# Gated cross-attention block followed by a routed eight-expert gated feed-forward

A Trainium2 kernel in raw Bass, and a series of changes to it. Each change is traced through the code, then its result is given.

The kernel handles 8,192 tokens as 16 chunks of 512, each chunk being four units of 128. Every engine walks the same software pipeline: step `s` projects chunk `s`, takes score maxima of chunk `s - 1`, attends for chunk `s - 2` and forms gate logits for chunk `s - 3`, with steps 4 to 13 in a hardware loop. The two `XC` buffers carry incoming chunks and are also used, in gate steps, for a copy of finished rows that the tensor engine transposes. After the steps, each row is scattered to a DRAM record in expert order, and 72 tiles of 128 records pass through the expert feed-forward and are scattered to the output. All ordering between engines is by hand-placed semaphore increments and waits, and the eight PSUM banks are shared among the stages.

## The inputs

The reference program's inputs, by name, type and shape:

~~~text
x: float32 [128, 64, 128]
ctx_1024: float32 [128, 64, 128]
g_xattn: float32 [1]
g_ffn: float32 [1]
L0_xattn_W_q: float32 [128, 128]
L0_xattn_b_q: float32 [128]
L0_xattn_W_k: float32 [128, 128]
L0_xattn_b_k: float32 [128]
L0_xattn_W_v: float32 [128, 128]
L0_xattn_b_v: float32 [128]
L0_xattn_W_o: float32 [128, 128]
L0_xattn_b_o: float32 [128]
L0_ffn_w_red: float32 [128, 16]
L0_ffn_wg: float32 [8, 16]
L0_ffn_W1: float32 [8, 128, 256]
L0_ffn_b1: float32 [8, 256]
L0_ffn_W2: float32 [8, 256, 128]
L0_ffn_b2: float32 [8, 128]
~~~

## The kernel

This version passes the check below. Parts that the changes do not touch are left out, as marked.

~~~python
from contextlib import ExitStack
import concourse.bass as bass
from concourse import mybir
ALU = mybir.AluOpType
ACT = mybir.ActivationFunctionType
F32 = mybir.dt.float32
BF16 = mybir.dt.bfloat16
U32 = mybir.dt.uint32
I32 = mybir.dt.int32
AX_X = mybir.AxisListType.X
P = 128
D = 128
H = 16
DK = D // H
S = 64
B = 128
N = B * S
UNIT = P
CU = 4
CT = CU * UNIT
NC_ = N // CT
NU = N // UNIT
GH = 8
G = H // GH
HR = P // GH
CJ = 4
EPS = 1e-5
ISC = float(DK) ** -0.5
NE = 8
GD = 16
HID = 256
HH = HID // P
NT = N // P + NE
RW = D + 4
R_RSTD, R_MEAN, R_GATE, R_ID = D, D + 1, D + 2, D + 3
NB = 8
def gated_block(nc, x, ctx_in, g_xattn, g_ffn, W_q, b_q, W_k, b_k, W_v, b_v, W_o, b_o, w_red, wg, W1, b1, W2, b2, out):
    es = ExitStack()
    with es:
        def sb(name, shape, dt=F32):
            return es.enter_context(nc.sbuf_tensor(name, shape, dt))
        def pb(name, shape, dt=F32):
            return es.enter_context(nc.psum_tensor(name, shape, dt))
        def sem(name):
            return es.enter_context(nc.semaphore(name))
        x_t = x.rearrange("(t two) s d -> (two s) t d", two=2)
        c_t = ctx_in.rearrange("(t two) s d -> (two s) t d", two=2)
        out_rows = out.rearrange("b s d -> (b s) d")
        records = nc.dram_tensor("records", [NT * P, RW], F32, kind="Internal").ap()
        ident = sb("ident", [P, P])
        w16 = sb("w16", [P, 2, G, GH, HR])
        wv = sb("wv", [P, D])
        wo = sb("wo", [P, 2, CJ, D])
# ... lines 54 to 80 left out
        XR = sb("XR", [P, NU, RW])
        X = XR[:, :, 0:D]
        XC = [sb(f"XC{i}", [P, CU, D]) for i in range(2)]
        C = [sb(f"C{i}", [P, CU, D]) for i in range(2)]
# ... lines 85 to 92 left out
        wmean = sb("wmean", [GD, 2])
        lg = sb("lg", [P, NU, NE])
        xn = sb("xn", [P, CU, D])
        xT = sb("xT", [P, CT])
        cT = sb("cT", [P, CT])
        Q16 = [sb(f"Q16{i}", [P, G, CT]) for i in range(2)]
        qb = sb("qb", [P, G, CT], BF16)
        kT = [sb(f"kT{i}", [P, G, CT]) for i in range(2)]
        kb = sb("kb", [P, G, CT], BF16)
        Kd = [sb(f"Kd{i}", [P, G, GH, CT], BF16) for i in range(2)]
        Qd = [sb(f"Qd{i}", [P, G, GH, CT]) for i in range(2)]
        V = [sb(f"V{i}", [P, CU, H, 32]) for i in range(2)]
        mx = sb("mx", [P, CU, G, GH, HR])
        PT = [sb(f"PT{i}", [P, H, S]) for i in range(2)]
        rec = sb("rec", [P, CJ * S])
        OT = [sb(f"OT{i}", [P, CJ, S]) for i in range(2)]
        ex, ky, ta, _ = (V[0][:, i].rearrange("p h r -> p (h r)").rearrange("p (u e) -> p u e", e=NE) for i in range(CU))
        tb, pf, tot, cmpb = (V[1][:, i].rearrange("p h r -> p (h r)").rearrange("p (u e) -> p u e", e=NE) for i in range(CU))
        wq, wk, bo, b1s = (PT[0][:, 2 * i:2 * i + 2, :].rearrange("p h q -> p (h q)") for i in range(4))
        b1s = b1s[0:NE * HH, :]
        tile_i, token = eid, pos[:, :].bitcast(I32)
        brow = PT[1][0:1, 0:2 * P // 32, :].rearrange("p h q -> p (h q)").rearrange("p (i g h r) -> p i g h r", i=2, g=G, h=GH)
        small = PT[0][:, :, :].rearrange("p h q -> p (h q)")
        kd0 = Kd[0][:, :, :, :].rearrange("p g h t -> p (g h t)").bitcast(F32)
        kd1 = Kd[1][:, :, :, :].rearrange("p g h t -> p (g h t)").bitcast(F32)
        w1 = kd0[:, 0:NE * HID].rearrange("p (e h) -> p e h", e=NE)
        w2 = kd0[:, NE * HID:2 * NE * HID].rearrange("p (e m c) -> p e m c", e=NE, m=HH)
        b2r = kd1[:, 0:NE * D].rearrange("p (e c) -> p e c", e=NE)
        qd0 = Qd[0][:, :, :, :].rearrange("p g h t -> p (g h t)")
        rr = [qd0[:, RW * i:RW * i + RW] for i in range(NB)]
        at = RW * NB
        fo = [qd0[:, at + D * i:at + D * i + D] for i in range(NB)]
        at += D * NB
        ft, fx, fxT = ([qd0[:, at + D * (2 * k + i):at + D * (2 * k + i) + D] for i in range(2)] for k in range(3))
        at += 6 * D
        w1s = [qd0[:, at + HID * i:at + HID * i + HID] for i in range(2)]
        at += 2 * HID
        fh = [qd0[:, at + HID * i:at + HID * i + HID].rearrange("p (m t) -> p m t", m=HH) for i in range(2)]
        cmpt = Qd[1][:, 0, 0:2, :].rearrange("p a b -> p (a b)")[:, 0:NT * NE].rearrange("p (t e) -> p t e", e=NE)
        oh = (Qd[1][:, 1, 0, :].bitcast(BF16))[:, 0:NU * NE].rearrange("p (u e) -> p u e", e=NE)
        s2p = [pb(f"s2p{i}", [P, 512]) for i in range(2)]
        s1p = [pb(f"s1p{i}", [P, 512]) for i in range(2)]
        pvp = pb("pvp", [P, 512])
        m0 = pb("m0", [P, 512])
        m1 = pb("m1", [P, 512])
        m2 = pb("m2", [P, 512])
        w_in = sem("w_in")
        memset_done = sem("memset_done")
        x_in = [sem(f"x_in{i}") for i in range(2)]
        c_in = [sem(f"c_in{i}") for i in range(2)]
        kd_in = [sem(f"kd_in{i}") for i in range(2)]
# ... lines 144 to 174 left out
        rec_ok = sem("rec_ok")
        ot_ok = sem("ot_ok")
        o_ps = sem("o_ps")
        x1_ok = sem("x1_ok")
        hm_ok = sem("hm_ok")
        fill_ok = sem("fill_ok")
        passed = sem("passed")
        we_in = sem("we_in")
        nrm_ok = sem("nrm_ok")
        wgn_ok = sem("wgn_ok")
        wgT_ok = sem("wgT_ok")
        wc_ok = sem("wc_ok")
        chain = sem("chain")
        pchain = sem("pchain")
        gs1 = sem("gs1")
        g_stat = sem("g_stat")
        g_rstd = sem("g_rstd")
        g_xn = sem("g_xn")
        g_cp = sem("g_cp")
        g_pay = sem("g_pay")
        g_tr = sem("g_tr")
        g_xT = sem("g_xT")
        g_lg = sem("g_lg")
        g_lgv = sem("g_lgv")
        diff_ok = sem("diff_ok")
        ex_ok = sem("ex_ok")
        oh_ok = sem("oh_ok")
        cnt_ps = sem("cnt_ps")
        pos_ok = sem("pos_ok")
        eid_ok = sem("eid_ok")
# ... lines 205 to 217 left out
        NW = 5 + 2 * CJ + 3 + 4
        def steps(eng, step):
            def at(s):
                step(s, s % 2, s < NC_, 1 <= s <= NC_, 2 <= s <= NC_ + 1, s >= 3)
            for s in range(4):
                at(s)
            with eng.Fori(2, NC_ // 2 - 1, 1) as i:
                for p in range(2):
                    step(2 * i + p, p, True, True, True, True)
            for s in range(NC_ - 2, NC_ + 3):
                at(s)
        def settle(eng):
            eng.sem_inc(passed, 1)
        def kd_count(s, p):
            return 256 * ((s + 1) // 2) if isinstance(s, int) else 128 * (s + p)
        def tiles(eng, step):
            for k in range(NB):
                step(k, k, min(k, 2), True)
            with eng.Fori(1, NT // NB, 1) as i:
                for q in range(NB):
                    step(NB * i + q, q, 2, True)
            for k in range(NT, NT + 2):
                step(k, k % NB, 3 if k > NT else 2, False)
        block = es.enter_context(nc.Block())
        @block.sync
        def _(sp):
# ... lines 244 to 247 left out
            for i, b_ in enumerate((b_q, b_k)):
                sp.dma_start(brow[:, i, :, :, 0:DK], b_.rearrange("(o g h d) -> o g h d", o=1, g=G, h=GH)).then_inc(w_in, 16)
            for b in range(2):
                for j in range(CJ):
# ... lines 252 to 255 left out
            sp.dma_start(gx[:, :], g_xattn.rearrange("(o n) -> o n", o=1).to_broadcast([P, 1])).then_inc(w_in, 16)
            sp.dma_start(gf[:, :], g_ffn.rearrange("(o n) -> o n", o=1).to_broadcast([P, 1])).then_inc(w_in, 16)
            sp.dma_start(wred[:, :], w_red).then_inc(w_in, 16)
            sp.dma_start(wgs[:, :], wg).then_inc(w_in, 16)
            sp.dma_start(b1s[:, :], b1.rearrange("e (m p) -> (e m) p", m=HH)).then_inc(w_in, 16)
            for c in range(2):
                sp.dma_start(XC[c][:, :, :], x_t[:, CU * c:CU * c + CU]).then_inc(x_in[c], 16)
                sp.dma_start(C[c][:, :, :], c_t[:, CU * c:CU * c + CU]).then_inc(c_in[c], 16)
            def step(s, p, proj, peak, attend, gate):
                if not isinstance(s, int) or s + 2 < NC_:
                    sp.wait_ge(cT_ps, s + 1)
                    cu = bass.ds(CU * (s + 2), CU)
                    sp.dma_start(C[p][:, :, :], c_t[:, cu]).then_inc(c_in[p], 16)
                if proj:
                    if isinstance(s, int) and s == 0:
                        sp.wait_ge(memset_done, 2)
                    if not isinstance(s, int) or s >= 2:
                        sp.wait_ge(s1_ps, 2 * CU * (s - 1))
                    sp.wait_ge(kb_ok, 2 * s + 2)
                    for g in range(G):
                        for h in range(GH):
                            r = slice(HR * h, HR * h + DK)
                            sp.dma_start(Kd[p][r, g, h, :], kb[r, g, :]).then_inc(kd_in[p], 16)
                if not isinstance(s, int) or s + 2 < NC_:
                    if gate:
                        sp.wait_ge(g_tr, s - 2)
                    else:
                        sp.wait_ge(xb_ok, s + 1)
                    sp.dma_start(XC[p][:, :, :], x_t[:, cu]).then_inc(x_in[p], 16)
            steps(sp, step)
            sp.wait_ge(s1_ps, 2 * NU)
            sp.dma_start(w1[:, :, :], W1.rearrange("e c h -> c e h")).then_inc(we_in, 16)
            for e in range(NE):
                sp.dma_start(w2[:, e], W2.rearrange("e (m p) c -> e p m c", m=HH)[e]).then_inc(we_in, 16)
            sp.dma_start(kd1[:, 0:NE * D],
                         b2.rearrange("(o e) c -> o (e c)", o=1).to_broadcast([P, NE * D])).then_inc(we_in, 16)
            sp.wait_ge(rec_out, 16 * NU)
            sp.wait_ge(g_lgv, NC_)
            def load(i, q):
                if not isinstance(i, int):
                    sp.wait_ge(scat[q], (i - q) * (16 // NB))
                sp.dma_start(rr[q], records[bass.ds(P * i, P), :]).then_inc(r_in[q], 16)
# ... lines 298 to 305 left out
        def _(pool):
            nc.gpsimd.memset(brow[:, :, :, :, :], 0.0).then_inc(pool_step, 1)
            nc.gpsimd.memset(one[:, :], 1.0)
            nc.gpsimd.memset(mhalf[:, :], -0.5)
            nc.gpsimd.memset(wo[:, :, :, :], 0.0)
            pool.wait_ge(pool_step, 1)
            nc.gpsimd.memset(brow[:, 1, :, :, DK:DK + 1], 1.0).then_inc(memset_done, 1)
            nc.gpsimd.memset(ident[:, :], 0.0).then_inc(pool_step, 1)
            pool.wait_ge(pool_step, 2)
            nc.gpsimd.affine_select(out=ident[:, :], in_=ident[:, :], compare_op=ALU.not_equal, fill=1.0, base=0,
                                    pattern=[[-1, P]], channel_multiplier=1).then_inc(setup_p, 1)
# ... lines 317 to 321 left out
            nc.gpsimd.memset(hmask[:, :], 1.0).then_inc(hm_ok, 1)
            pool.wait_ge(hm_ok, 1)
            nc.gpsimd.affine_select(out=hmask[:, :], in_=hmask[:, :], compare_op=ALU.is_ge, fill=0.0, base=0,
                                    pattern=[[-HR, GH]], channel_multiplier=1).then_inc(hm_ok, 1)
            pool.wait_ge(hm_ok, 2)
            nc.gpsimd.affine_select(out=hmask[:, :], in_=hmask[:, :], compare_op=ALU.is_ge, fill=0.0, base=HR - 1,
                                    pattern=[[HR, GH]], channel_multiplier=-1).then_inc(hm_ok, 1)
            nc.gpsimd.memset(tri[:, :], 1.0)
            nc.gpsimd.memset(ones[:, :], 1.0)
# ... lines 331 to 334 left out
            nc.gpsimd.iota(token[:, :], pattern=[[P, NU]], base=0, channel_multiplier=1).then_inc(pchain, 1)
            pool.wait_ge(pchain, 1)
            nc.gpsimd.affine_select(out=tri[:, :], in_=tri[:, :], compare_op=ALU.is_gt, fill=0.0, base=0,
                                    pattern=[[1, P]], channel_multiplier=-1)
            nc.gpsimd.tensor_copy(tile_no[:, :], tile_i[:, :])
            nc.gpsimd.tensor_copy(XR[:, :, R_ID].bitcast(I32), token[:, :])
            nc.gpsimd.memset(blank[:, R_ID:R_ID + 1].bitcast(I32), N).then_inc(pchain, 1)
            pool.wait_ge(pchain, 2)
            pool.dma_start(records.rearrange("(t p) w -> p t w", p=P),
                           blank[:, :].rearrange("p (o w) -> p o w", o=1).to_broadcast([P, NT, RW])).then_inc(fill_ok, 16)
            pool.wait_ge(nrm_ok, 1)
            nc.gpsimd.tensor_tensor(nrm[:, 1:2], nrm[:, 0:1], nrm[:, 3:4], ALU.pow).then_inc(nrm_ok, 1)
            pool.wait_ge(setup_a, 1)
            pool.wait_ge(w_in, 16 * NW)
            nc.gpsimd.tensor_scalar(tgbo[:, :], bo[:, :], tg[:, 0:1], None, ALU.mult).then_inc(pool_step, 1)
            pool.wait_ge(pool_step, 3)
            def norm(c, p):
                pool.wait_ge(stats, c + 1)
                nc.gpsimd.tensor_tensor(rstd[:, :], ve[:, :], mhalf[:, :], ALU.pow).then_inc(rstd_ok, 1)
                pool.wait_ge(rstd_ok, c + 1)
                if not isinstance(c, int) or c >= 1:
                    pool.wait_ge(xT_ps, c)
                settle(pool)
                for u in range(CU):
# ... lines 359 to 361 left out
                for u in range(CU):
                    i = nc.gpsimd.tensor_tensor(X[:, bass.ds(CU * c + u, 1), :].rearrange("p o d -> p (o d)"),
                                                XC[p][:, u, :], tgbo[:, :], ALU.add)
                i.then_inc(xb_ok, 1)
            norm(0, 0)
            def gate_norm(c):
                pool.wait_ge(g_stat, c + 1)
                nc.gpsimd.tensor_tensor(grstd[:, :], gve[:, :], mhalf[:, :], ALU.pow).then_inc(g_rstd, 1)
                pool.wait_ge(g_rstd, c + 1)
                settle(pool)
                nc.gpsimd.tensor_copy(XR[:, bass.ds(CU * c, CU), R_MEAN], gmv[:, :, 0])
                nc.gpsimd.tensor_copy(XR[:, bass.ds(CU * c, CU), R_RSTD], grstd[:, :]).then_inc(g_pay, 1)
            def step(s, p, proj, peak, attend, gate):
                if gate:
                    if proj:
                        pool.wait_ge(xb_ok, s + 1)
                    else:
                        pool.wait_ge(g_tr, s - 4)
                    pool.wait_ge(x1_ok, CU * (s - 2))
                    settle(pool)
                    nc.gpsimd.tensor_copy(XC[p][:, :, :], X[:, bass.ds(CU * (s - 3), CU), :]).then_inc(g_cp, 1)
                    gate_norm(s - 3)
                if proj and (not isinstance(s, int) or s + 1 < NC_):
                    norm(s + 1, 1 - p)
            steps(pool, step)
            pool.wait_ge(fill_ok, 16)
            pool.wait_ge(pos_ok, 1)
            pool.wait_ge(gate_ok, 1)
            for u in range(NU):
                nc.gpsimd.indirect_dma_start(out=records, out_offset=bass.IndirectOffsetOnAxis(ap=pos[:, u:u + 1], axis=0),
                                             in_=XR[:, u, :], in_offset=None).then_inc(rec_out, 16)
            def scatter(i, q):
                pool.wait_ge(f_out, i + 1)
                settle(pool)
                nc.gpsimd.indirect_dma_start(
                    out=out_rows, out_offset=bass.IndirectOffsetOnAxis(ap=rr[q][:, R_ID:R_ID + 1].bitcast(U32), axis=0),
                    in_=fo[q], in_offset=None, bounds_check=N - 1, oob_is_err=False).then_inc(scat[q], 16)
            def tstep(k, q, head, tail):
                if head >= 2:
                    scatter(k - 2, (q + NB - 2) % NB)
            tiles(pool, tstep)
        @block.scalar
        def _(act):
            act.wait_ge(w_in, 16 * NW)
            nc.scalar.activation(tg[:, :], gx[:, :], ACT.Tanh).then_inc(setup_a, 1)
            act.wait_ge(setup_t, 1)
            nc.scalar.mul(b16[:, 0, :], m0[:, 0:G], ISC).then_inc(setup_a, 1)
            nc.scalar.activation(b16[:, 1, :], m0[:, G:2 * G], ACT.Copy).then_inc(setup_a, 1)
            act.wait_ge(setup_a, 3)
            nc.scalar.activation(tgf[:, :], gf[:, :], ACT.Tanh).then_inc(setup_a, 1)
            def exp(s, u):
                c = s - 2
                for g in range(G):
                    act.wait_ge(s2_ps, 2 * CU * c + 2 * u + g + 1)
                    if u < 2:
                        if not isinstance(s, int) or s >= 3:
                            act.wait_ge(pv_ps, CU * c + u - 1)
                    else:
                        act.wait_ge(pv_ps, CU * c + u - 1)
                    nc.scalar.activation(PT[u % 2][:, GH * g:GH * g + GH, :], s2p[g][:, :].rearrange("p (h q) -> p h q", h=GH),
                                         ACT.Exp).then_inc(pt_ok, 1)
            def step(s, p, proj, peak, attend, gate):
                if proj:
                    act.wait_ge(xT_ps, s + 1)
                    if not isinstance(s, int) or s >= 4:
                        act.wait_ge(g_lg, s - 3)
                    nc.scalar.activation(xT[:, :], m0[:, :], ACT.Copy).then_inc(xT_sb, 1)
                    act.wait_ge(cT_ps, s + 1)
                    nc.scalar.activation(cT[:, :], m1[:, :], ACT.Copy).then_inc(cT_sb, 1)
                if attend:
                    exp(s, 0)
                if proj:
                    if not isinstance(s, int) or s >= 1:
                        act.wait_ge(kd_in[1 - p], kd_count(s, p))
                    for g, m in enumerate((m0, m1)):
                        act.wait_ge(k_ps, 2 * s + g + 1)
                        nc.scalar.activation(kb[:, g, :], m[:, :], ACT.Identity, bias=b16[:, 1, g:g + 1]).then_inc(kb_ok, 1)
                if attend:
                    for u in range(1, CU):
                        exp(s, u)
                if proj:
                    for g, m in enumerate((m0, m1)):
                        nc.scalar.activation(kT[p][:, g, :], m[:, :], ACT.Identity, bias=b16[:, 1, g:g + 1]).then_inc(k_sb, 1)
                if peak:
                    if isinstance(s, int) and s == 1:
                        act.wait_ge(hm_ok, 3)
                    act.wait_ge(qm_ok, 2 * s)
                    for h in range(GH):
                        a = nc.scalar.activation(Qd[1 - p][:, 1, h, :], Q16[1 - p][:, 1, :], ACT.Copy, scale=hmask[:, h:h + 1])
                    a.then_inc(qd_a, 1)
                if proj:
                    for g, m in enumerate(s1p):
                        act.wait_ge(q_ps, 2 * s + g + 1)
                        nc.scalar.activation(Q16[p][:, g, :], m[:, :], ACT.Identity, bias=b16[:, 0, g:g + 1],
                                             scale=ISC).then_inc(q_sb, 1)
                if gate:
                    act.wait_ge(g_tr, s - 2)
                    nc.scalar.activation(xT[:, :], m1[:, :], ACT.Copy).then_inc(g_xT, 1)
            steps(act, step)
            act.wait_ge(diff_ok, 1)
            nc.scalar.activation(ex, lg[:, :, :], ACT.Exp).then_inc(ex_ok, 1)
            act.wait_ge(eid_ok, 1)
            def tstep(k, q, head, tail):
                if head >= 1 and (tail or k == NT):
                    i, p = k - 1, 1 - q % 2
                    e = act.value_load(eid[0:1, bass.ds(i, 1)], min_val=0, max_val=NE - 1)
                    act.wait_ge(f_h, i + 1)
                    if not isinstance(i, int) or i >= 2:
                        act.wait_ge(f_o, i - 1)
                    for m in range(HH):
                        a = nc.scalar.activation(fh[p][:, m, :], s1p[p][:, P * m:P * m + P], ACT.Gelu,
                                                 bias=b1c[:, bass.ds(e, 1), m])
                    a.then_inc(f_g, 1)
            tiles(act, tstep)
        @block.vector
        def _(dve):
# ... lines 478 to 484 left out
            nc.vector.tensor_copy(w16[:, 0, :, :, 0:DK], wq[:, :].rearrange("p (g h d) -> p g h d", g=G, h=GH))
            nc.vector.tensor_copy(w16[:, 1, :, :, 0:DK], wk[:, :].rearrange("p (g h d) -> p g h d", g=G, h=GH)).then_inc(setup_v, 1)
            def stat(c, p):
                dve.wait_ge(x_in[p], 16 * (c // 2) + 16 if isinstance(c, int) else 8 * (c - p) + 16)
                if not isinstance(c, int) or c >= 1:
                    dve.wait_ge(xn_ok, c)
                for u in range(CU):
                    i = nc.vector.bn_stats(st[:, u, :], XC[p][:, u, :])
                i.then_inc(stat_step, 1)
                dve.wait_ge(stat_step, 2 * c + 1)
                settle(dve)
                for u in range(CU):
                    i = nc.vector.bn_aggr(mv[:, u, :], st[:, u, :])
                i.then_inc(stat_step, 1)
                dve.wait_ge(stat_step, 2 * c + 2)
                nc.vector.tensor_scalar_add(ve[:, :], mv[:, :, 1], EPS).then_inc(stats, 1)
            def peak_of(s, u):
                for g in range(G):
                    dve.wait_ge(s1_ps, 2 * CU * (s - 1) + 2 * u + g + 1)
                    if u == 0 and g == 0 and (not isinstance(s, int) or s >= 2):
                        dve.wait_ge(mT_ps, 2 * s - 2)
                    nc.vector.tensor_reduce(mx[:, u, g, :, DK], s1p[g][:, :].rearrange("p (h k) -> p h k", h=GH),
                                            AX_X, ALU.max).then_inc(mx_ok, 1)
            def norm_of(s, u):
                n = CU * (s - 2) + u
                dve.wait_ge(pv_ps, n + 1)
                nc.vector.reciprocal(rec[:, :], pvp[:, CJ * S:2 * CJ * S]).then_inc(rec_ok, 1)
                dve.wait_ge(rec_ok, n + 1)
                if u >= 2 or not isinstance(s, int) or s >= 3:
                    dve.wait_ge(o_ps, n - 1)
                nc.vector.tensor_tensor(OT[u % 2][:, :, :].rearrange("p g q -> p (g q)"), pvp[:, 0:CJ * S], rec[:, :],
                                        ALU.mult).then_inc(ot_ok, 1)
            def x1_of(s, u):
                n = CU * (s - 2) + u
                dve.wait_ge(o_ps, n + 1)
                dve.wait_ge(xb_ok, s - 1)
                xu = X[:, bass.ds(n, 1), :].rearrange("p o d -> p (o d)")
                nc.vector.scalar_tensor_tensor(out=xu, in0=m2[:, 0:D], scalar=tg[:, 0:1], in1=xu,
                                               op0=ALU.mult, op1=ALU.add).then_inc(x1_ok, 1)
            vc = [0]
            def link(i):
                vc[0] += 1
                i.then_inc(chain, 1)
                dve.wait_ge(chain, vc[0])
# ... lines 529 to 541 left out
            dve.wait_ge(setup_t, 3)
            nc.vector.tensor_copy(wgT[:, :], m2[0:GD, 0:NE]).then_inc(wgT_ok, 1)
            dve.wait_ge(setup_t, 4)
            nc.vector.tensor_copy(wc[:, :], pvp[:, 0:NE]).then_inc(wc_ok, 1)
            def gate_stat(c):
                dve.wait_ge(x1_ok, CU * c + CU)
                if not isinstance(c, int) or c >= 1:
                    dve.wait_ge(g_pay, c)
                settle(dve)
                for u in range(CU):
                    i = nc.vector.bn_stats(gst[:, u, :], X[:, bass.ds(CU * c + u, 1), :].rearrange("p o d -> p (o d)"))
                i.then_inc(gs1, 1)
                dve.wait_ge(gs1, 2 * c + 1)
                settle(dve)
                for u in range(CU):
                    i = nc.vector.bn_aggr(gmv[:, u, :], gst[:, u, :])
                i.then_inc(gs1, 1)
                dve.wait_ge(gs1, 2 * c + 2)
                nc.vector.tensor_scalar_add(gve[:, :], gmv[:, :, 1], EPS).then_inc(g_stat, 1)
            def gate_keep(c):
                dve.wait_ge(g_lg, c + 1)
                dve.wait_ge(g_pay, c + 1)
                cu = bass.ds(CU * c, CU)
                nc.vector.tensor_tensor(lg[:, cu, :], pvp[:, 0:CU * NE].rearrange("p (u e) -> p u e", e=NE),
                                        XR[:, cu, R_RSTD:R_RSTD + 1].to_broadcast([P, CU, NE]), ALU.mult).then_inc(g_lgv, 1)
            stat(0, 0)
            def step(s, p, proj, peak, attend, gate):
                if peak:
                    peak_of(s, 0)
                if attend:
                    norm_of(s, 0)
                if gate:
                    gate_stat(s - 3)
                if peak:
                    peak_of(s, 1)
                if attend:
                    norm_of(s, 1)
                    x1_of(s, 0)
                if peak:
                    peak_of(s, 2)
                    peak_of(s, 3)
                if proj and (not isinstance(s, int) or s + 1 < NC_):
                    stat(s + 1, 1 - p)
                if attend:
                    norm_of(s, 2)
                    x1_of(s, 1)
                if peak:
                    for g, m in enumerate(s1p):
                        dve.wait_ge(mT_ps, 2 * (s - 1) + g + 1)
                        nc.vector.tensor_tensor(Q16[1 - p][:, g, :], Q16[1 - p][:, g, :], m[:, :],
                                                ALU.subtract).then_inc(qm_ok, 1)
                    dve.wait_ge(qm_ok, 2 * s - 1)
                    if isinstance(s, int) and s == 1:
                        dve.wait_ge(hm_ok, 3)
                    for h in range(GH):
                        i = nc.vector.tensor_scalar(Qd[1 - p][:, 0, h, :], Q16[1 - p][:, 0, :], hmask[:, h:h + 1], None, ALU.mult)
                    i.then_inc(qd_v, 1)
                if attend:
                    norm_of(s, 3)
                    x1_of(s, 2)
                if proj:
                    for g in range(G):
                        dve.wait_ge(q_sb, 2 * s + g + 1)
                        i = nc.vector.tensor_copy(qb[:, g, :], Q16[p][:, g, :])
                    i.then_inc(qb_ok, 1)
                if attend:
                    x1_of(s, 3)
                if proj:
                    dve.wait_ge(v_ps, s + 1)
                    if isinstance(s, int) and s < 2:
                        dve.wait_ge(setup_p, 2)
                    for b in range(2):
                        r = slice(S * b, S * b + S)
                        i = nc.vector.tensor_tensor(
                            V[p][r, :, :, HR * b:HR * b + DK],
                            m0[r, :].rearrange("p (u h d) -> p u h d", u=CU, h=H),
                            bv[r, :].rearrange("p (o h d) -> p o h d", o=1, h=H).to_broadcast([S, CU, H, DK]), ALU.add)
                    i.then_inc(v_sb, 1)
                if gate:
                    gate_keep(s - 3)
            steps(dve, step)
            dve.wait_ge(g_lgv, NC_)
            def col(a, n=1):
                return small[:, a * NU:a * NU + n * NU]
            def wide(ap):
                return ap.rearrange("p (u o) -> p u o", o=1).to_broadcast([P, NU, NE])
            def per_expert(ap):
                return ap.rearrange("p (o e) -> p o e", o=1).to_broadcast([P, NU, NE])
            link(nc.vector.tensor_reduce(col(0), lg[:, :, :], AX_X, ALU.max))
            nc.vector.tensor_tensor(lg[:, :, :], lg[:, :, :], wide(col(0)), ALU.subtract).then_inc(diff_ok, 1)
            dve.wait_ge(ex_ok, 1)
            nc.vector.tensor_reduce(col(1), ex, AX_X, ALU.add)
# ... lines 634 to 640 left out
            link(nc.vector.tensor_reduce(col(5), ky, AX_X, ALU.max))
            nc.vector.tensor_tensor(oh[:, :, :], ky, wide(col(5)), ALU.is_equal).then_inc(oh_ok, 1)
            dve.wait_ge(cnt_ps, 2)
            nc.vector.tensor_copy(tot, m1[:, :].rearrange("p (u e) -> p u e", e=NE))
# ... lines 645 to 676 left out
            def ft_norm(i, q):
                p = q % 2
                if isinstance(i, int):
                    dve.wait_ge(r_in[q], 16 * (i // NB) + 16)
                else:
                    dve.wait_ge(r_in[q], (i - q) * (16 // NB) + 16)
                if not isinstance(i, int) or i >= 2:
                    dve.wait_ge(f_tr, i - 1)
                nc.vector.tensor_scalar(fx[p], rr[q][:, 0:D], rr[q][:, R_MEAN:R_MEAN + 1], rr[q][:, R_RSTD:R_RSTD + 1],
                                        ALU.subtract, ALU.mult).then_inc(f_xn, 1)
            def ft_copy(i, q):
                p = q % 2
                dve.wait_ge(f_tr, i + 1)
                if not isinstance(i, int) or i >= 2:
                    dve.wait_ge(f_h, i - 1)
                nc.vector.tensor_copy(fxT[p], s2p[p][:, 0:P]).then_inc(f_xT, 1)
            def stage(i, q):
                p = q % 2
                e = dve.value_load(eid[0:1, bass.ds(i, 1)], min_val=0, max_val=NE - 1)
                if not isinstance(i, int) or i >= 2:
                    dve.wait_ge(f_h, i - 1)
                nc.vector.tensor_copy(w1s[p], w1[:, bass.ds(e, 1), :].rearrange("p o h -> p (o h)")).then_inc(f_w, 1)
            def ft_out(i, q):
                p = q % 2
                e = dve.value_load(eid[0:1, bass.ds(i, 1)], min_val=0, max_val=NE - 1)
                dve.wait_ge(f_o, i + 1)
                nc.vector.tensor_tensor(ft[p], (m0, m1)[p][:, 0:D], b2r[:, bass.ds(e, 1), :].rearrange("p o c -> p (o c)"),
                                        ALU.add).then_inc(f_t, 1)
                dve.wait_ge(f_t, i + 1)
                if not isinstance(i, int) or i >= NB:
                    dve.wait_ge(scat[q], (i - q) * (16 // NB))
                nc.vector.scalar_tensor_tensor(out=fo[q], in0=ft[p], scalar=rr[q][:, R_GATE:R_GATE + 1],
                                               in1=rr[q][:, 0:D], op0=ALU.mult, op1=ALU.add).then_inc(f_out, 1)
# ... lines 710 to 730 left out
        def _(pe):
# ... lines 732 to 737 left out
            nc.tensor.transpose(s1p[0][:, 0:NE * HH], b1s[:, :], ident[0:NE * HH, 0:NE * HH])
            nc.tensor.transpose(m1[0:GD, 0:P], wred[:, :], ident[:, :]).then_inc(setup_t, 1)
            pe.wait_ge(wgn_ok, 1)
            nc.tensor.transpose(m2[0:GD, 0:NE], wgn[:, :], ident[0:NE, 0:NE]).then_inc(setup_t, 1)
            pe.wait_ge(wgT_ok, 2)
            nc.tensor.matmul(pvp[:, 0:NE], wredT[:, :], wgT[:, :], start=True, stop=True).then_inc(setup_t, 1)
            pe.wait_ge(wc_ok, 1)
            pe.wait_ge(setup_a, 3)
            pe.wait_ge(setup_v, 3)
            def scores2(s, u, p):
                for g in range(G):
                    n = 2 * CU * (s - 2) + 2 * u + g
                    if u or not isinstance(s, int) or s >= 3:
                        pe.wait_ge(pt_ok, n - 1)
                    if u == 0:
                        pe.wait_ge(qd_a if g else qd_v, s - 1)
                    for b in range(2):
                        t = slice(UNIT * u + S * b, UNIT * u + S * b + S)
                        i = nc.tensor.matmul(s2p[g][S * b:S * b + S, :].rearrange("p (h q) -> p h q", h=GH),
                                             kT[p][:, g, t], Qd[p][:, g, :, t], start=True, stop=True)
                    i.then_inc(s2_ps, 1)
            def scores1(s, u, p):
                for g in range(G):
                    n = 2 * CU * (s - 1) + 2 * u + g
                    if u or not isinstance(s, int) or s >= 2:
                        pe.wait_ge(mx_ok, n - 1)
                    for b in range(2):
                        t = slice(UNIT * u + S * b, UNIT * u + S * b + S)
                        i = nc.tensor.matmul(s1p[g][S * b:S * b + S, :].rearrange("p (h q) -> p h q", h=GH),
                                             qb[:, g, t], Kd[p][:, g, :, t], start=True, stop=True)
                    i.then_inc(s1_ps, 1)
            def values(s, u, p):
                n = CU * (s - 2) + u
                pe.wait_ge(pt_ok, 2 * n + 2)
                if u == 0:
                    pe.wait_ge(v_sb, s - 1)
                    if not isinstance(s, int) or s >= 4:
                        pe.wait_ge(g_lgv, s - 3)
                if u or not isinstance(s, int) or s >= 3:
                    pe.wait_ge(ot_ok, n)
                for j in range(CJ):
                    nc.tensor.matmul(pvp[32 * j:32 * j + 32, CJ * S:2 * CJ * S], ksum[:, :],
                                     PT[u % 2][:, 4 * j:4 * j + 4, :].rearrange("p h q -> p (h q)"),
                                     start=True, stop=False, skip_group_check=True)
                for g in range(4):
                    for j in range(CJ):
                        i = nc.tensor.matmul(pvp[32 * j:32 * j + 32, S * g:S * g + S], V[p][:, u, 4 * j + g, :],
                                             PT[u % 2][:, 4 * j + g, :], start=False, stop=(g == 3), skip_group_check=True)
                i.then_inc(pv_ps, 1)
            def project_out(s, u):
                n = CU * (s - 2) + u
                pe.wait_ge(ot_ok, n + 1)
                if u or not isinstance(s, int) or s > 2:
                    pe.wait_ge(x1_ok, n)
                for g in range(4):
                    for b in range(2):
                        i = nc.tensor.matmul(m2[S * b:S * b + S, 0:D], OT[u % 2][:, g, :], wo[:, b, g, :],
                                             start=(g == 0), stop=(g == 3), skip_group_check=True)
                i.then_inc(o_ps, 1)
            def step(s, p, proj, peak, attend, gate):
                if proj:
# ... lines 799 to 803 left out
                    i.then_inc(xT_ps, 1)
                    pe.wait_ge(c_in[p], 16 * (s // 2) + 16 if isinstance(s, int) else 8 * (s - p) + 16)
                    for u in range(CU):
                        i = nc.tensor.transpose(m1[:, UNIT * u:UNIT * u + UNIT], C[p][:, u, :], ident[:, :])
                    i.then_inc(cT_ps, 1)
                if attend:
                    scores2(s, 0, p)
# ... lines 811 to 814 left out
                if proj:
                    pe.wait_ge(xT_sb, s + 1)
                    pe.wait_ge(cT_sb, s + 1)
                    for g, m in enumerate((m0, m1)):
# ... lines 819 to 853 left out
                if gate:
# ... lines 855 to 857 left out
                    for u in range(CU):
                        i = nc.tensor.transpose(m1[:, UNIT * u:UNIT * u + UNIT], XC[p][:, u, :], ident[:, :])
                    i.then_inc(g_tr, 1)
                if attend:
                    project_out(s, 2)
                if proj:
                    pe.wait_ge(k_sb, 2 * s + 2)
                    for u in range(CU):
                        i = nc.tensor.matmul(m0[:, D * u:D * u + D], cT[:, UNIT * u:UNIT * u + UNIT], wv[:, :],
                                             start=(u == 0), stop=(u == CU - 1), skip_group_check=True)
                    i.then_inc(v_ps, 1)
                if attend:
                    project_out(s, 3)
                if gate:
                    pe.wait_ge(g_xT, s - 2)
                    if attend:
                        pe.wait_ge(ot_ok, CU * (s - 1))
                    else:
                        pe.wait_ge(g_lgv, s - 3)
                    for u in range(CU):
                        i = nc.tensor.matmul(pvp[:, NE * u:NE * u + NE], xT[:, UNIT * u:UNIT * u + UNIT], wc[:, :],
                                             start=True, stop=True, skip_group_check=True)
                    i.then_inc(g_lg, 1)
            steps(pe, step)
            pe.wait_ge(oh_ok, 1)
            nc.tensor.matmul(m0[:, :], tri[:, :], oh[:, :, :].rearrange("p u e -> p (u e)"), start=True, stop=True).then_inc(cnt_ps, 1)
            nc.tensor.matmul(m1[:, :], ones[:, :], oh[:, :, :].rearrange("p u e -> p (u e)"), start=True, stop=True).then_inc(cnt_ps, 1)
            pe.wait_ge(eid_ok, 1)
            pe.wait_ge(we_in, 16 * (2 + NE))
            def tstep(k, q, head, tail):
                p = q % 2
                if tail:
                    pe.wait_ge(f_xn, k + 1)
                    if not isinstance(k, int) or k >= 2:
                        pe.wait_ge(f_xT, k - 1)
                    nc.tensor.transpose(s2p[p][:, 0:P], fx[p], ident[:, :]).then_inc(f_tr, 1)
                if head >= 1 and (tail or k == NT):
                    i, r = k - 1, 1 - p
# ... lines 896 to 915 left out
_INS = ["x", "ctx_1024", "g_xattn", "g_ffn", "L0_xattn_W_q", "L0_xattn_b_q", "L0_xattn_W_k", "L0_xattn_b_k",
        "L0_xattn_W_v", "L0_xattn_b_v", "L0_xattn_W_o", "L0_xattn_b_o", "L0_ffn_w_red", "L0_ffn_wg",
        "L0_ffn_W1", "L0_ffn_b1", "L0_ffn_W2", "L0_ffn_b2"]
def kernel(**inputs):
# ... lines 920 to 925 left out
    for name in _INS:
        a = _np.ascontiguousarray(inputs[name])
        arrays[f"in_{name}"] = a
        args.append(nc.dram_tensor(f"in_{name}", a.shape, _mybir.dt.from_np(a.dtype), kind="ExternalInput").ap())
    args.append(nc.dram_tensor("out_0", (B, S, D), F32, kind="ExternalOutput").ap())
# ... lines 931 to 934 left out
~~~

## The check

Each version is built for the chip and then run in the instruction-level simulator with its race detector on. The run must end, and the outputs must be finite and agree with the reference within bounds. A version can fail by a data race (a PSUM bank conflict among them), a semaphore race, a deadlock, NaN or inf, wrong values, a read of memory that it has not written, or a refusal by the build. The simulator fills memory that was never written with NaN and refuses most reads of bytes that still belong to an earlier tile.

## Change 1, to the kernel above

~~~diff
--- before.py
+++ after.py
@@ -265,6 +265,8 @@
                 if not isinstance(s, int) or s + 2 < NC_:
                     sp.wait_ge(cT_ps, s + 1)
                     cu = bass.ds(CU * (s + 2), CU)
+                    sp.wait_ge(xb_ok, s + 1)
+                    sp.dma_start(XC[p][:, :, :], x_t[:, cu]).then_inc(x_in[p], 16)
                     sp.dma_start(C[p][:, :, :], c_t[:, cu]).then_inc(c_in[p], 16)
                 if proj:
                     if isinstance(s, int) and s == 0:
~~~

This adds, in the sync engine's `step`, a load of `XC[p]` after a wait on `xb_ok`, ahead of the load of `C[p]`, and keeps the later load. Two things are to be checked: whether each count of `x_in[p]` that `stat` waits for still means that its chunk has landed, and whether the gate's copy and transposes of `XC[p]` are ordered against the added load.

`stat` expects one increment of 16 per chunk: `x_in[0]` at 16 for chunk 0, 32 for chunk 2, 48 for chunk 4. The load ahead of the steps gives 16. In step 0 the added load of chunk 2 raises it to 32, and the kept load of the same chunk raises it to 48.

Before the kept load, sync waits for `memset_done` at 2, `kb_ok` at 2 and `xb_ok` at 1. `xb_ok` at 1 follows `stat(0, 0)`, which saw only 16; none of these waits covers 32. The Trainium skill's page "DMA: Bandwidth & Descriptors" says that a shared queue does not order two DMAs' writes. Two writes of `XC[0]` are therefore unordered. Their bytes agree, but chunk 2's second copy reaches 48, so `stat(4, 0)` can run before chunk 4 lands.

From step 3, Pool's gate copy into `XC[p]` waits for `xb_ok` at `s + 1`. The added load waits for that and `cT_ps`, not `g_tr`, so it can overwrite the copy. That second fault arises three steps later.

Verdict: it fails with a data race.

Result: the version failed with a data race.

~~~text
RaceCondition: Single-core race (core 0)
WRITE(XC0) without proper synchronization with prior op WRITE(XC0) that updates x_in0 to 32, but this WRITE only waited on x_in0 >= 16. Both are SDMA packets (numbered per (queue, engine) ring, over the whole run, in the order their producers registered them): prior is packets on HWDGE queue of SP (qSPDynamicHW) engines 0,1,2,3,4,5,6,7,8,9,10,11,12,13,14,15 (#24 on engine 0); current is packets on HWDGE queue of SP (qSPDynamicHW) engines 0,1,2,3,4,5,6,7,8,9,10,11,12,13,14,15 (#42 on engine 0): same ring (engine 0), but no packet from #24 up to (not including) #42 carries DMB or WB, and a bit o [cut]
[cut]
~~~

## Change 2, to the kernel above

~~~diff
--- before.py
+++ after.py
@@ -277,10 +277,9 @@
                             r = slice(HR * h, HR * h + DK)
                             sp.dma_start(Kd[p][r, g, h, :], kb[r, g, :]).then_inc(kd_in[p], 16)
                 if not isinstance(s, int) or s + 2 < NC_:
+                    sp.wait_ge(xb_ok, s + 1)
                     if gate:
                         sp.wait_ge(g_tr, s - 2)
-                    else:
-                        sp.wait_ge(xb_ok, s + 1)
                     sp.dma_start(XC[p][:, :, :], x_t[:, cu]).then_inc(x_in[p], 16)
             steps(sp, step)
             sp.wait_ge(s1_ps, 2 * NU)
~~~

This makes the sync engine wait on `xb_ok` before every reload of `XC[p]`, with the wait on `g_tr` added to it in gate steps. Two things are to be checked: whether `xb_ok` can reach `s + 1` without the load that this wait holds back, and whether the reload of `XC[p]` still follows the gate transposes that read it.

`xb_ok` rises once per `norm(c, p)`, so `s + 1` means that `norm(s, p)` has run. Pool calls it in its step `s - 1`, or as `norm(0, 0)` ahead of the steps. It needs `stats` at `s + 1` and `xT_ps` at `s`, hence chunk `s` in `XC[p]` and the transposes of chunk `s - 1`. Chunks 0 and 1 are loaded before the steps; a later chunk `s` is loaded by sync's step `s - 2`. The load held back brings chunk `s + 2`: at step 3, `xb_ok` at 4 needs chunk 3, while chunk 5 waits. The `C` load and the 16 `Kd` loads of step `s` are issued ahead of the wait, and in gate steps Pool's copy, which the transposes behind `g_tr` read, already waits for `xb_ok` at `s + 1`, so no circle closes.

The gate transposes raise `g_tr` once per gate step from step 3, to `s - 2` in step `s`. `sp.wait_ge(g_tr, s - 2)` still stands before the `dma_start`: 1 at step 3, 11 at step 13, the last reload. Steps 0 to 2 have no gate work, and there `xb_ok` follows Pool's last reads of `XC[p]`.

Verdict: it passes the check.

Result: the version passed the check.

## Change 3, to the kernel above

~~~diff
--- before.py
+++ after.py
@@ -128,6 +128,8 @@
         w1s = [qd0[:, at + HID * i:at + HID * i + HID] for i in range(2)]
         at += 2 * HID
         fh = [qd0[:, at + HID * i:at + HID * i + HID].rearrange("p (m t) -> p m t", m=HH) for i in range(2)]
+        at += HID * 2
+        b1t = [qd0[:, at + HH * i:at + HH * i + HH] for i in range(2)]
         cmpt = Qd[1][:, 0, 0:2, :].rearrange("p a b -> p (a b)")[:, 0:NT * NE].rearrange("p (t e) -> p t e", e=NE)
         oh = (Qd[1][:, 1, 0, :].bitcast(BF16))[:, 0:NU * NE].rearrange("p (u e) -> p u e", e=NE)
         s2p = [pb(f"s2p{i}", [P, 512]) for i in range(2)]
@@ -189,7 +191,6 @@
         gs1 = sem("gs1")
         g_stat = sem("g_stat")
         g_rstd = sem("g_rstd")
-        g_xn = sem("g_xn")
         g_cp = sem("g_cp")
         g_pay = sem("g_pay")
         g_tr = sem("g_tr")
@@ -423,10 +424,10 @@
             def step(s, p, proj, peak, attend, gate):
                 if proj:
                     act.wait_ge(xT_ps, s + 1)
+                    nc.scalar.activation(xT[:, :], m0[:, :], ACT.Copy).then_inc(xT_sb, 1)
+                    act.wait_ge(cT_ps, s + 1)
                     if not isinstance(s, int) or s >= 4:
                         act.wait_ge(g_lg, s - 3)
-                    nc.scalar.activation(xT[:, :], m0[:, :], ACT.Copy).then_inc(xT_sb, 1)
-                    act.wait_ge(cT_ps, s + 1)
                     nc.scalar.activation(cT[:, :], m1[:, :], ACT.Copy).then_inc(cT_sb, 1)
                 if attend:
                     exp(s, 0)
~~~

This adds the `b1t` views, removes the semaphore `g_xn`, and moves the scalar engine's wait on `g_lg` from before the projection's write of `xT` to before that of `cT`. Two things are to be checked: whether no code uses `g_xn` and `b1t` stays inside `qd0`, and whether the logit matmuls that read `xT` are ordered before that write of `xT`.

The gate's hand-overs include `g_stat`, `g_rstd` and `g_pay` for the statistics, `g_cp` for Pool's copy, `g_tr` for the transposes, `g_xT` for the scalar engine's copy, and `g_lg` and `g_lgv` for the logits. Each has its own semaphore, and `g_xn` carries none of them. `qd0` has 2 × 8 × 512 = 8,192 fp32 elements per partition. Its views end at 1,056 (`rr`), 2,080 (`fo`), 2,848 (`ft`, `fx`, `fxT`), 3,360 (`w1s`) and 3,872 (`fh`). The two `b1t` views of 2 end at 3,876, inside and disjoint.

The logit matmuls that read `xT` close PE's step `s - 1` and bring `g_lg` to `s - 3`. The write of `xT` in step `s` still follows `act.wait_ge(xT_ps, s + 1)`, which a PE instruction of step `s` posts. The Trainium skill's page "TensorE: Matmul & The Clock Gate" says that matmuls complete in program order, so the logit matmuls are finished by then. At step 4, `xT_ps` at 5 implies `g_lg` at 1. The moved wait is already met and blocks nothing.

Verdict: it passes the check.

Result: the version passed the check.
